# A change to a kernel

A Trainium2 kernel in raw Bass. Each change is traced through the code before it is run; then its result is given, and at the end why.

## The inputs

From the reference program:

~~~python
kernel_name = 'mk_decoder_postln_d1_seqx_r8_eb86b8'
~~~

The reference program's inputs, by name, type and shape:

~~~text
x: float32 [8, 128, 512]
ctx_4096: float32 [8, 128, 512]
mask_1x1xSxS2_ff0: float32 [1, 1, 128, 128]
L0_attn_w_in: float32 [1284, 512]
L0_attn_conv_w: float32 [768, 4]
L0_attn_conv_b: float32 [768]
L0_attn_A_log: float32 [4]
L0_attn_D: float32 [4]
L0_attn_dt_bias: float32 [4]
L0_attn_w_out: float32 [512, 512]
L0_attn_ln1_w: float32 [512]
L0_attn_ln2_w: float32 [512]
L0_attn_gate_w: float32 [1792, 512]
L0_attn_up_w: float32 [1792, 512]
L0_attn_down_w: float32 [512, 1792]
L0_xattn_Wq: float32 [4096, 512]
L0_xattn_Wk: float32 [1024, 512]
L0_xattn_Wv: float32 [1024, 512]
L0_xattn_Wo: float32 [512, 4096]
L0_xattn_q_norm_w: float32 [128]
L0_xattn_k_norm_w: float32 [128]
L0_ffn_router_w: float32 [4, 512]
L0_ffn_A: float32 [4, 16, 512]
L0_ffn_B: float32 [4, 512, 16]
~~~

## The kernel

This version passes the check below. Parts that the changes do not touch are left out, as marked.

~~~python
from contextlib import ExitStack
import concourse.bass as bass
from concourse import mybir
B, L, DM = 8, 128, 512
P = 128
KT = DM // P
HALF = 4
NTOK = HALF * L
NH, DSTATE, DCONV = 4, 128, 4
NCONV = 6
NPIECE = NCONV + NH
INTER = 1792
MLP_IT = INTER // (2 * P)
GROUPS, GH, HD = 8, 4, 128
# ... lines 15 to 18 left out
def build_program(nc, x, ctx_t, mask, consts, fold_in, chan, rows, w_dt, w_in, w_out, w_gu, w_dn,
# ... lines 20 to 27 left out
    with ctx:
# ... lines 29 to 134 left out
        n_ssq, n_var, n_rstd, n_x = sem("n_ssq"), sem("n_var"), sem("n_rstd"), sem("n_x")
# ... lines 136 to 158 left out
        o_mm, o_add = sem("o_mm"), sem("o_add")
# ... lines 160 to 200 left out
        def kv_bank(g, n, j):
            return bank[2 + j % 2] if isinstance(g, int) and g == n == 0 else bank[2]
# ... lines 203 to 205 left out
        def _(sp_eng):
# ... lines 207 to 257 left out
            sp_eng.wait_ge(n_x, 16)
# ... lines 259 to 267 left out
            with sp_eng.Fori(1, MLP_IT - 1) as c:
                next_mlp(c)
            sp_eng.wait_ge(gu_l, 4 * MLP_IT)
            sp_eng.dma_start(raw_a[:, :], w_q[0]).then_inc(ld_q, 16)
            sp_eng.wait_ge(dn_l, 2 * MLP_IT)
# ... lines 273 to 275 left out
            sp_eng.wait_ge(n_x, 24)
# ... lines 277 to 289 left out
            with sp_eng.Fori(0, GROUPS - 1) as g:
                next_group(g)
            for b in range(B):
                sp_eng.wait_ge(n_x, 33 + b)
# ... lines 294 to 296 left out
        def _(pe):
            mm = nc.tensor.matmul
            def mm3(o, l_hi, l_lo, r_hi, r_lo, first, last):
                mm(o, l_hi, r_hi, start=first, stop=False)
                mm(o, l_hi, r_lo, start=False, stop=False)
                return mm(o, l_lo, r_hi, start=False, stop=last)
            def norm_t(i, banks):
                pe.wait_ge(n_x, i + 1)
# ... lines 305 to 366 left out
            def out_step(b):
# ... lines 368 to 371 left out
                elif b:
                    pe.wait_ge(o_add, b if b < 6 else b - 1)
# ... lines 374 to 425 left out
            for i in range(8, 12):
                norm_t(i, tb)
                out_step(i - 4)
            norm_t(12, tb)
            pe.wait_ge(y1_done, 8)
            def gu_step(c, k, n, turn=None):
                m_i = 2 * n + k
                pe.wait_ge(gu_l, 4 * c + 2 * k + 2)
                if not (isinstance(c, int) and 4 * c + m_i < 2):
                    pe.wait_ge(h_done, 4 * c + m_i - 1)
                tok = slice(n * NTOK, (n + 1) * NTOK)
                for which in range(2):
                    if which and turn is not None:
                        norm_t(turn, tb)
                    o = bank[(2, 4)[m_i % 2] + which]
                    for kk in range(KT):
                        c0 = GU_COL + (2 * k + which) * 512 + kk * P
                        t = mm3(o[:, :], w_hi[:, c0:c0 + P], w_lo[:, c0:c0 + P],
                                act_hi[:, kk, tok], act_lo[:, kk, tok], kk == 0, kk == KT - 1)
                t.then_inc(gu_mm, 1)
            def dn_step(c, b):
                pe.wait_ge(hlo_done, 4 * c + 2 * (b // HALF) + 2)
                if b == 0:
                    pe.wait_ge(dn_l, 2 * c + 2)
                if b == 0:
                    pe.wait_ge(o_add, 8 + 8 * c)
                elif b >= 2:
                    pe.wait_ge(o_add, 8 + 8 * c + b - 1)
                tok = slice(b * L, (b + 1) * L)
                for k in range(2):
                    c0 = DN_COL + k * 512
                    t = mm3(bank[6 + b % 2][:, :], h_hi[:, k, tok], h_lo[:, k, tok],
                            w_hi[:, c0:c0 + 512], w_lo[:, c0:c0 + 512], k == 0, k == 1)
                t.then_inc(o_mm, 1)
            def kv_step(g, n, j):
                i = 8 * g + 4 * n + j
                pe.wait_ge(wkv_l, 2 * g + 2)
                if isinstance(g, int) and g == n == 0:
                    if j >= 2:
                        pe.wait_ge(kraw_done, j - 1)
                else:
                    pe.wait_ge(kraw_done, i)
                tok = slice((4 * n + j) * L, (4 * n + j + 1) * L)
                for k in range(KT):
                    c0 = WKV_COL + k * 256
                    t = mm3(kv_bank(g, n, j)[:, 0:256], ctx_hi[:, k, tok], ctx_lo[:, k, tok],
                            w_hi[:, c0:c0 + 256], w_lo[:, c0:c0 + 256], k == 0, k == KT - 1)
                t.then_inc(kv_mm, 1)
            def mlp_step(c):
                first, last = (isinstance(c, int) and c == x for x in (0, MLP_IT - 1))
                if first:
                    pe.wait_ge(n_lo, 12)
                gu_step(c, 0, 0)
                if first:
                    norm_t(13, tb)
                    norm_t(14, tb)
                gu_step(c, 1, 0, 15 if first else None)
                if first:
                    pe.wait_ge(n_lo, 16)
                gu_step(c, 0, 1)
                gu_step(c, 1, 1)
                for b in range(B):
                    dn_step(c, b)
                    if last and b >= 3:
                        if b < 7:
                            norm_t(13 + b, tb)
                            if b == 3:
                                pe.wait_ge(h_done, 4 * MLP_IT - 1)
                            kv_step(0, 0, b - 3)
                        else:
# ... lines 496 to 502 stand in the diff
                pe.wait_ge(wq_l, 4 * g + h + 1)
                r = 5 * n + h
                wait_bank(g, r)
                tok = slice(n * NTOK, (n + 1) * NTOK)
                for k in range(KT):
                    c0 = WQ_COL[h] + k * P
                    t = mm3(bank[r % 2][:, :], w_hi[:, c0:c0 + P], w_lo[:, c0:c0 + P],
                            act_hi[:, k, tok], act_lo[:, k, tok], k == 0, k == KT - 1)
                t.then_inc(q_mm, 1)
            def wait_bank(g, r):
                pr = (r - 2) % 10
                gg = g if r >= 2 else g - 1
                if isinstance(gg, int) and gg < 0:
                    return
                n, hh = pr // 5, pr % 5
                if hh < 4:
                    pe.wait_ge(q_ev, 8 * gg + 4 * n + hh + 1)
                else:
                    pe.wait_ge(kt_ev, 2 * gg + n + 1)
            def qs_step(g, n):
                u = 2 * g + n
                pe.wait_ge(qp_done, 4 * u + 4)
                if not (isinstance(g, int) and u == 0):
                    pe.wait_ge(qv_done, u)
                mm(bank[7][:, 0:GH * 16], fold[:, :], qpart[:, n, :], start=True, stop=True).then_inc(qs_mm, 1)
            def kt_step(g, n):
                pe.wait_ge(kn_done, 2 * g + n + 1)
                wait_bank(g, 5 * n + 4)
                for j in range(HALF):
                    t = nc.tensor.transpose(bank[(5 * n + 4) % 2][:, j * P:(j + 1) * P], kraw[:, j, :], ident)
                t.then_inc(kt_mm, 1)
            def s_step(g, jj):
                n, j = jj // HALF, jj % HALF
                t_i = 8 * g + jj
                pe.wait_ge(q_ev, 8 * g + 4 * n + 4)
                pe.wait_ge(kt_ev, 2 * g + n + 1)
                if not (isinstance(g, int) and t_i == 0):
                    pe.wait_ge(s_done, t_i)
                tok = slice(j * L, (j + 1) * L)
                for h in range(GH):
                    t = mm(bank[3][:, h * L:(h + 1) * L], q_t[:, n, h, tok], k_t[:, n, tok],
                           start=True, stop=True)
                t.then_inc(s_mm, 1)
            def pt_step(g, jj):
                t_i = 8 * g + jj
                pe.wait_ge(p_norm, t_i + 1)
                if not (isinstance(g, int) and t_i == 0):
                    pe.wait_ge(ptlo_done, t_i)
                for h in range(GH):
                    t = nc.tensor.transpose(bank[4][:, h * L:(h + 1) * L], pb[:, jj % 2, h, :], ident)
                t.then_inc(pt_mm, 1)
            def pv_step(g, jj):
                t_i = 8 * g + jj
                pe.wait_ge(ptlo_done, t_i + 1)
                if not (isinstance(g, int) and t_i == 0):
                    pe.wait_ge(otlo_done, t_i)
                n, j = jj // HALF, jj % HALF
                mm3(bank[5][:, :], v_hi[:, n, j, :], v_lo[:, n, j, :], pt_hi[:, :], pt_lo[:, :], True, True)\
                    .then_inc(pv_mm, 1)
            def d_step(g, jj):
                t_i = 8 * g + jj
                pe.wait_ge(otlo_done, t_i + 1)
                if not (isinstance(g, int) and t_i == 0):
                    pe.wait_ge(d_add, t_i)
                for h in range(GH):
                    hs = slice(h * L, (h + 1) * L)
                    c0 = WO_COL[h]
                    if jj == 0:
                        pe.wait_ge(wo_l, 4 * g + h + 1)
                    t = mm3(bank[6][:, :], ot_hi[:, hs], ot_lo[:, hs], w_hi[:, c0:c0 + 512],
# ... lines 573 to 600 left out
            pe.wait_ge(o_add, 8 + 8 * MLP_IT)
# ... lines 602 to 609 left out
            with pe.Fori(0, GROUPS - 1) as g:
# ... lines 611 to 625 left out
            def f_norm_t(i):
                pe.wait_ge(n_x, i + 1)
# ... lines 628 to 652 left out
            def last_slot(jj, fill):
                if jj < 7:
                    s_step(last, jj + 1)
                for step, b in fill:
                    step(b)
                pt_step(last, jj)
                d_step(last, jj - 1)
                pv_step(last, jj)
            last = GROUPS - 1
            for jj in range(1, 4):
                slot(last, jj, lead=False)
# ... lines 664 to 672 left out
            d_step(last, 7)
# ... lines 674 to 689 left out
        def _(act):
            A = nc.scalar.activation
            def square(i):
                if i < 8:
                    act.wait_ge(ld_x[i], 16)
                else:
                    act.wait_ge(o_add, i - 7)
# ... lines 697 to 824 left out
            def wout_hi(k):
                if k == 0:
                    act.wait_ge(ld_wout, 16)
                    act.wait_ge(in_mm, 14)
                A(w_hi[:, OUT_COL + k * 512:OUT_COL + (k + 1) * 512], raw_b[:, k * 512:(k + 1) * 512],
                  ACT.Copy).then_inc(wout_h, 1)
            wout_hi(0)
            wout_hi(1)
            conv_silu(11)
            y_split(3)
            in_evac(16)
            wout_hi(2)
            wout_hi(3)
            in_evac(17)
            in_evac(18)
            in_evac(19)
            x_evac(4)
            decay(4)
            x_evac(5)
            decay(5)
            tb = (bank[0], bank[1])
            def gu_hi(c, i):
                act.wait_ge(ld_gu, 16 * c + 16)
                if isinstance(c, int) and c == 0:
                    act.wait_ge(in_mm, 20)
                else:
                    act.wait_ge(gu_mm, 4 * c)
                A(w_hi[:, GU_COL + i * 512:GU_COL + (i + 1) * 512], raw_a[:, i * 512:(i + 1) * 512],
                  ACT.Copy).then_inc(gu_h, 1)
            def dn_hi(c, i):
                act.wait_ge(ld_dn, 16 * c + 16)
                if not (isinstance(c, int) and c == 0):
                    act.wait_ge(o_mm, 8 + 8 * c)
                A(w_hi[:, DN_COL + i * 512:DN_COL + (i + 1) * 512], raw_b[:, i * 512:(i + 1) * 512],
                  ACT.Copy).then_inc(dn_h, 1)
            gu_hi(0, 0)
            square(8)
            y_split(4)
            x_evac(6)
            decay(6)
            gu_hi(0, 1)
            square(9)
            y_split(5)
            x_evac(7)
            decay(7)
            gu_hi(0, 2)
            square(10)
            y_split(6)
            gu_hi(0, 3)
            y_split(7)
            for i in range(8, 12):
                square(i + 3)
                norm_hi(i, tb)
            square(15)
            norm_hi(12, tb)
            def silu(c, m_i):
                act.wait_ge(gu_mm, 4 * c + m_i + 1)
                if not (isinstance(c, int) and 4 * c + m_i < 2):
                    act.wait_ge(h_done, 4 * c + m_i - 1)
                A(sg[:, m_i % 2, :], bank[(2, 4)[m_i % 2]][:, :], ACT.Silu).then_inc(silu_done, 1)
            def h_split(c, m_i):
                act.wait_ge(h_done, 4 * c + m_i + 1)
                if not (isinstance(c, int) and c == 0):
                    act.wait_ge(o_mm, 8 + 8 * c - 4 + 4 * (m_i // 2))
                k, n = m_i % 2, m_i // 2
                A(h_hi[:, k, n * NTOK:(n + 1) * NTOK], hb[:, m_i % 2, :], ACT.Copy).then_inc(hhi_done, 1)
            def ctx_split(i):
                act.wait_ge(ld_ctx[i % 2], 16 * (i // 2 + 1))
                if i == 0:
                    act.wait_ge(o_mm, 8)
                    act.wait_ge(n_x, 16)
# ... lines 896 to 902 stand in the diff
                        norm_hi(13, tb)
                        norm_hi(14, tb)
                    h_split(c, m_i)
                    if m_i == 0:
                        dn_hi(c, 0)
# ... lines 908 to 916 stand in the diff
                        wkv_hi(0, 0)
                        wkv_hi(0, 1)
                if not last:
                    for i in range(4):
                        gu_hi(c + 1, i)
            def wkv_hi(g, i):
                act.wait_ge(ld_kv, 16 * g + 16)
                if isinstance(g, int) and g == 0:
                    act.wait_ge(o_mm, 8)
                else:
                    act.wait_ge(kv_mm, 8 * g)
                A(w_hi[:, WKV_COL + i * 512:WKV_COL + (i + 1) * 512], raw_b[:, i * 512:(i + 1) * 512],
                  ACT.Copy).then_inc(wkv_h, 1)
            def wq_hi(g, h):
                act.wait_ge(ld_q, 16 * g + 16)
                if isinstance(g, int) and g == 0:
                    act.wait_ge(*((o_mm, 8) if h < 2 else (gu_mm, 4 * MLP_IT)))
                else:
                    act.wait_ge(q_mm, 8 * g - 4 + h + 1)
                A(w_hi[:, WQ_COL[h]:WQ_COL[h] + 512], raw_a[:, h * 512:(h + 1) * 512],
                  ACT.Copy).then_inc(wq_h, 1)
            def wo_hi(g, h):
                act.wait_ge(ld_o, 16 * g + 16)
                if isinstance(g, int) and g == 0:
                    act.wait_ge(o_mm, 8 + 8 * MLP_IT)
                else:
                    act.wait_ge(d_mm, 8 * g)
# ... lines 944 to 950 stand in the diff
                i = 8 * g + 4 * n + h
                act.wait_ge(q_mm, i + 1)
                if not (isinstance(g, int) and i < 2):
                    act.wait_ge(qtr_done, i - 1)
                A(q2[:, h % 2, :], bank[(5 * n + h) % 2][:, :], ACT.Square).then_inc(qsq_done, 1)
                if not (isinstance(g, int) and 8 * g + 4 * n < 8):
                    act.wait_ge(s_mm, 8 * g + 4 * n - 4)
                A(q_t[:, n, h, :], bank[(5 * n + h) % 2][:, :], ACT.Copy).then_inc(q_ev, 1)
            def kv_evac(g, n, j):
                i = 8 * g + 4 * n + j
                act.wait_ge(kv_mm, i + 1)
                if not (isinstance(g, int) and i == 0):
                    act.wait_ge(ksq_done, i)
                if j == 0 and not (isinstance(g, int) and 2 * g + n == 0):
                    act.wait_ge(kvar_done, 2 * g + n)
                A(junk[:, 0:HD], kv_bank(g, n, j)[:, 0:HD], ACT.Square, accum_out=kv[:, 0, j:j + 1])\
                    .then_inc(ksq_done, 1)
                if not (isinstance(g, int) and 8 * g + 4 * n < 8):
                    act.wait_ge(pv_mm, 8 * g + 4 * n - 4 + max(0, j - 1))
                A(v_hi[:, n, j, :], kv_bank(g, n, j)[:, HD:2 * HD], ACT.Copy).then_inc(vhi_done, 1)
            def kt_evac(g, n):
                u = 2 * g + n
                act.wait_ge(kt_mm, u + 1)
                if isinstance(g, int) and u == 0:
                    act.wait_ge(setup_p, 1)
                if not (isinstance(g, int) and u < 2):
                    act.wait_ge(s_mm, 8 * g + 4 * n - 3)
                A(k_t[:, n, :], bank[(5 * n + 4) % 2][:, :], ACT.Copy, scale=qk_w[:, 0:1]).then_inc(kt_ev, 1)
            def softmax_exp(g, jj):
                t_i = 8 * g + jj
                act.wait_ge(max_done, t_i + 1)
                for h in range(GH):
                    t = A(pb[:, jj % 2, h, :], pb[:, jj % 2, h, :], ACT.Exp, bias=nmax[:, jj % 2, h:h + 1],
                          accum_out=psum_[:, jj % 2, h:h + 1])
                t.then_inc(p_exp, 1)
            def pt_evac(g, jj):
                act.wait_ge(pt_mm, 8 * g + jj + 1)
                if not (isinstance(g, int) and 8 * g + jj == 0):
                    act.wait_ge(pv_mm, 8 * g + jj)
                A(pt_hi[:, :], bank[4][:, :], ACT.Copy).then_inc(pthi_done, 1)
            def ot_evac(g, jj):
                act.wait_ge(pv_mm, 8 * g + jj + 1)
                if not (isinstance(g, int) and 8 * g + jj == 0):
                    act.wait_ge(d_mm, 8 * g + jj)
                A(ot_hi[:, :], bank[5][:, :], ACT.Copy).then_inc(othi_done, 1)
            def slot(g, jj, lead=True, refill=True):
                n, j = jj // HALF, jj % HALF
                pg, pn = (g, 1) if n == 0 else (g + 1, 0)
                if j == 0:
                    kv_evac(pg, pn, 0)
                if j < 3:
                    q_evac(pg, pn, j + 1)
                    kv_evac(pg, pn, j + 1)
                else:
                    kt_evac(pg, pn)
                    if lead:
                        q_evac(g + 1, n, 0)
                pt_evac(g, jj)
                softmax_exp(*((g, jj + 1) if j < 3 else (pg, 4 * pn)))
                if refill and jj in WQ_SLOT:
                    for h in WQ_SLOT[jj]:
                        wq_hi(g + 1, h)
                if jj == 0 and not (isinstance(g, int) and g == 0):
                    for h in range(GH):
                        wo_hi(g, h)
                if refill and jj == 2:
                    wkv_hi(g + 1, 0)
                    wkv_hi(g + 1, 1)
                ot_evac(g, jj)
            def ln_apply(i):
                act.wait_ge(n_b, i - 15)
                A(res[:, i - 16, :], res[:, i - 16, :], ACT.Identity, bias=lnb[:, i - 16:i - 15],
                  scale=rstd[:, i:i + 1]).then_inc(n_x, 1)
# ... lines 1024 to 1041 left out
            with act.Fori(0, GROUPS - 1) as g:
# ... lines 1043 to 1051 left out
            def last_norm(b):
                act.wait_ge(n_rstd, 33 + b)
                act.wait_ge(mr_done, b + 1)
                A(res[:, b, :], res[:, b, :], ACT.Identity, bias=mr[:, b:b + 1], scale=rstd[:, 32 + b:33 + b])\
                    .then_inc(n_x, 1)
# ... lines 1057 to 1065 left out
            def ln2_apply(i):
                act.wait_ge(n_b, 9 + i - 27)
                A(res[:, i - 24, :], res[:, i - 24, :], ACT.Identity, bias=lnb[:, i - 24:i - 23],
                  scale=rstd[:, i:i + 1]).then_inc(n_x, 1)
# ... lines 1070 to 1083 left out
            last = GROUPS - 1
            for jj in range(1, 4):
                slot(last, jj, lead=False, refill=False)
            def last_slot(jj, apply, tiles):
# ... lines 1088 to 1091 left out
                pt_evac(last, jj)
                if jj < 7:
                    softmax_exp(last, jj + 1)
# ... lines 1095 to 1097 left out
                ot_evac(last, jj)
# ... lines 1099 to 1119 left out
        def _(pool):
# ... lines 1121 to 1140 left out
            TT(diag_d[:, :, :], row_sb[:, 2 * DM + NH:2 * DM + 2 * NH].unsqueeze(2).to_broadcast([P, NH, L]),
               ident.unsqueeze(1).to_broadcast([P, NH, L]), ALU.mult).then_inc(diag_done, 1)
            TT(qk_w[:, :], chan_sb[:, nq:nq + 1], chan_sb[:, nq + 1:nq + 2], ALU.mult).then_inc(setup_p, 1)
            for p in range(2, 6):
                win_rest(p)
            def decay_in(b):
                pool.wait_ge(dt_done, b // HALF + 1)
                if b == 0:
                    pool.wait_ge(ld_small[6], 16)
                if b >= 2:
                    pool.wait_ge(em_done, b - 1)
                    pool.wait_ge(cum_mm, b - 1)
                TT(md[:, b % 2, :, :], dt_sb[:, b * NH:(b + 1) * NH].unsqueeze(2).to_broadcast([P, NH, L]),
                   tri.unsqueeze(1).to_broadcast([P, NH, L]), ALU.mult).then_inc(md_done, 1)
            def decay_out(b):
                pool.wait_ge(exp_done, b + 1)
                TT(em[:, b % 2, :, :], em[:, b % 2, :, :], md[:, b % 2, :, :], ALU.mult).then_inc(em_done, 1)
            def y_rest(b):
                pool.wait_ge(yhi_done, b + 1)
                lo(y_lo[:, b % 4, :, :], yb[:, b % 2, :, :], y_hi[:, b % 4, :, :], ylo_done)
            for i in range(4, 8):
                rsqrt(i)
                win_rest(i + 2)
            decay_in(0)
            decay_in(1)
            def wout_rest(k):
                pool.wait_ge(wout_h, k + 1)
                s = slice(OUT_COL + k * 512, OUT_COL + (k + 1) * 512)
                lo(w_lo[:, s], raw_b[:, k * 512:(k + 1) * 512], w_hi[:, s], wout_l)
            decay_out(0)
            decay_in(2)
            decay_out(1)
            decay_in(3)
            decay_out(2)
            y_rest(0)
            decay_out(3)
            y_rest(1)
            decay_in(4)
            y_rest(2)
            wout_rest(0)
            wout_rest(1)
            decay_in(5)
            y_rest(3)
            wout_rest(2)
            wout_rest(3)
            def gu_rest(c, i):
                pool.wait_ge(gu_h, 4 * c + i + 1)
                s = slice(GU_COL + i * 512, GU_COL + (i + 1) * 512)
                lo(w_lo[:, s], raw_a[:, i * 512:(i + 1) * 512], w_hi[:, s], gu_l)
            def dn_rest(c, i):
                pool.wait_ge(dn_h, 2 * c + i + 1)
                s = slice(DN_COL + i * 512, DN_COL + (i + 1) * 512)
                lo(w_lo[:, s], raw_b[:, i * 512:(i + 1) * 512], w_hi[:, s], dn_l)
            decay_out(4)
            decay_in(6)
            decay_out(5)
            decay_in(7)
            gu_rest(0, 0)
            y_rest(4)
            decay_out(6)
            rsqrt(8)
            y_rest(5)
            decay_out(7)
            gu_rest(0, 1)
            rsqrt(9)
            gu_rest(0, 2)
            y_rest(6)
            rsqrt(10)
            y_rest(7)
            gu_rest(0, 3)
            for i in range(11, 16):
# ... lines 1212 to 1221 stand in the diff
                    tok = slice(n * NTOK, (n + 1) * NTOK)
                    lo(h_lo[:, k, tok], hb[:, m_i % 2, :], h_hi[:, k, tok], hlo_done)
# ... lines 1224 to 1231 stand in the diff
                        wq_rest(0, 1)
                        wkv_rest(0, 0)
                        wkv_rest(0, 1)
                if not last:
                    for i in range(4):
                        gu_rest(c + 1, i)
            def wkv_rest(g, i):
                pool.wait_ge(wkv_h, 2 * g + i + 1)
                s = slice(WKV_COL + i * 512, WKV_COL + (i + 1) * 512)
                lo(w_lo[:, s], raw_b[:, i * 512:(i + 1) * 512], w_hi[:, s], wkv_l)
            def wq_rest(g, h):
                pool.wait_ge(wq_h, 4 * g + h + 1)
                s = slice(WQ_COL[h], WQ_COL[h] + 512)
                lo(w_lo[:, s], raw_a[:, h * 512:(h + 1) * 512], w_hi[:, s], wq_l)
            def wo_rest(g, h):
                pool.wait_ge(wo_h, 4 * g + h + 1)
# ... lines 1248 to 1254 stand in the diff
                u = 2 * g + n
                pool.wait_ge(qv_done, u + 1)
                if not (isinstance(g, int) and u < 2):
                    pool.wait_ge(s_done, 4 * u - 4)
                TT(qr[:, 4 * n:4 * n + 4, :].rearrange("p h j -> p (h j)"),
                   qv[:, 4 * n:4 * n + 4, :].rearrange("p h j -> p (h j)"), pow_m[:, 0:4 * HALF], ALU.pow)\
                    .then_inc(qr_done, 1)
            def q_rsqrt_part(ready, h0, h1, done):
                pool.wait_ge(ready, 1)
                TT(qr[:, h0:h1, :].rearrange("p h j -> p (h j)"), qv[:, h0:h1, :].rearrange("p h j -> p (h j)"),
                   pow_m[:, 0:(h1 - h0) * HALF], ALU.pow).then_inc(done, 1)
            def k_rsqrt(g, n):
                pool.wait_ge(kvar_done, 2 * g + n + 1)
                if not (isinstance(g, int) and 2 * g + n == 0):
                    pool.wait_ge(kn_done, 2 * g + n)
                TT(kv[:, 2, :], kv[:, 1, :], pow_m[:, 0:HALF], ALU.pow).then_inc(kr_done, 1)
            def p_scale(g, jj):
                pool.wait_ge(p_rec, 8 * g + jj + 1)
                TT(pb[:, jj % 2, :, :], pb[:, jj % 2, :, :],
                   prec[:, jj % 2, :].unsqueeze(2).to_broadcast([P, GH, L]), ALU.mult).then_inc(p_norm, 1)
            def slot(g, jj, refill=True):
                n, j = jj // HALF, jj % HALF
                pg, pn = (g, 1) if n == 0 else (g + 1, 0)
                if j == 2:
                    k_rsqrt(pg, pn)
                p_scale(*((g, jj + 1) if j < 3 else (pg, 4 * pn)))
                if j == 2:
                    q_rsqrt(pg, pn)
                if refill and jj in WQ_SLOT:
                    for h in WQ_SLOT[jj]:
                        wq_rest(g + 1, h)
                if jj == 0 and not (isinstance(g, int) and g == 0):
                    for h in range(GH):
                        wo_rest(g, h)
                if refill and jj == 2:
                    wkv_rest(g + 1, 0)
                    wkv_rest(g + 1, 1)
            for i in range(16, 24):
                rsqrt(i)
                if i in (19, 20):
                    wq_rest(0, i - 17)
            k_rsqrt(0, 0)
            q_rsqrt_part(qva_done, 0, 3, qra_done)
            q_rsqrt_part(qv_done, 3, 4, qr_done)
            wo_rest(0, 0)
            wo_rest(0, 1)
            wo_rest(0, 2)
            p_scale(0, 0)
            wo_rest(0, 3)
            slot(0, 0)
            with pool.Fori(0, GROUPS - 1) as g:
                for jj in range(1, 8):
                    slot(g, jj)
                slot(g + 1, 0, refill=False)
            last = GROUPS - 1
            for jj in range(1, 4):
                slot(last, jj, refill=False)
                rsqrt(23 + jj)
            for jj in range(4, 8):
                if jj < 7:
                    p_scale(last, jj + 1)
                if jj > 4:
                    rsqrt(22 + jj)
            def dl_sum(k):
                pool.wait_ge(dl_cp, k + 1)
                b = BY_ACT[k]
                TT(res[:, b, :], res[:, b, :], xn[:, k, :], ALU.add).then_inc(dl_pool, 1)
            rsqrt(30)
            rsqrt(31)
            dl_sum(0)
# ... lines 1325 to 1329 left out
        def _(dve):
# ... lines 1331 to 1342 left out
            def rms_x(i):
# ... lines 1344 to 1348 left out
                STT(xn[:, i % 2, :], res[:, i % 8, :], rstd[:, i:i + 1],
                    row_sb[:, i // 8 * DM:(i // 8 + 1) * DM], ALU.mult, ALU.mult).then_inc(n_x, 1)
# ... lines 1351 to 1426 left out
            def add_res(i, b, o):
                dve.wait_ge(o_mm, i + 1)
                TT(res[:, b, :], res[:, b, :], bank[o][:, :], ALU.add).then_inc(o_add, 1)
# ... lines 1430 to 1456 left out
            dt_out(1)
            conv(8)
            att_mul(2)
            y_out(1)
            conv(9)
            att_mul(3)
            y_out(2)
            conv(10)
            y_out(3)
            conv(11)
            add_res(0, 0, OUT_BANK[0])
            att_mul(4)
            rms_var(8)
            att_mul(5)
            y_out(4)
            add_res(1, 1, OUT_BANK[1])
            rms_x(8)
            rms_var(9)
            att_mul(6)
            y_out(5)
            add_res(2, 2, OUT_BANK[2])
            rms_x(9)
            rms_var(10)
            att_mul(7)
            y_out(6)
            add_res(3, 3, OUT_BANK[3])
            y_out(7)
            rms_x(10)
            rms_var(11)
            norm_lo(8, tb)
            add_res(4, 4, OUT_BANK[4])
            rms_x(11)
            rms_var(12)
            norm_lo(9, tb)
            add_res(5, 5, OUT_BANK[5])
            rms_var(13)
            norm_lo(10, tb)
            rms_x(12)
            add_res(6, 6, OUT_BANK[6])
            rms_var(14)
            norm_lo(11, tb)
            rms_x(13)
            add_res(7, 7, OUT_BANK[7])
            rms_var(15)
            norm_lo(12, tb)
            rms_x(14)
            def ln_stats(i):
                b = i % 8
                n = i - 15 - sum(32 + x < i for x in BY_ACT)
                if n >= 3:
                    dve.wait_ge(n_mv, n - 2)
                V.bn_stats(bst[:, n % 2, :], res[:, b, :]).then_inc(n_bn, 1)
                dve.wait_ge(n_bn, n)
                V.bn_aggr(mv[:, i, :], bst[:, n % 2, :]).then_inc(n_mv, 1)
                dve.wait_ge(n_mv, n)
                TS(var[:, i:i + 1], mv[:, i, 1:2], EPS, None, ALU.add).then_inc(n_var, 1)
            def ln_bias(i):
                dve.wait_ge(n_rstd, i + 1)
                STT(lnb[:, i % 8:i % 8 + 1], mv[:, i, 0:1], -1.0, rstd[:, i:i + 1], ALU.mult, ALU.mult)\
                    .then_inc(n_b, 1)
            def ctx_rest(i):
                dve.wait_ge(cx_h, i + 1)
                cs = slice(i % 2 * 512, (i % 2 + 1) * 512)
                lo(ctx_lo[:, i // 2, cs], raw_b[:, 1024 + i % 2 * 512:1536 + i % 2 * 512],
                   ctx_hi[:, i // 2, cs], cx_l)
            def v_rest(g, n, j):
                i = 8 * g + 4 * n + j
                dve.wait_ge(vhi_done, i + 1)
                lo(v_lo[:, n, j, :], kv_bank(g, n, j)[:, HD:2 * HD], v_hi[:, n, j, :], vlo_done)
                if j == 0 and not (isinstance(g, int) and 2 * g + n == 0):
# ... lines 1527 to 1533 stand in the diff
                    if not (isinstance(c, int) and 4 * c + m_i < 2):
                        dve.wait_ge(hlo_done, 4 * c + m_i - 1)
                    TT(hb[:, m_i % 2, :], sg[:, m_i % 2, :], bank[(3, 5)[m_i % 2]][:, :], ALU.mult)\
                        .then_inc(h_done, 1)
                    if first:
                        if m_i == 0:
                            norm_lo(13, tb)
# ... lines 1541 to 1554 stand in the diff
                        dve.wait_ge(o_add, 9 + 8 * c + b)
                        ln_stats(16 + b)
                        if b >= 1:
                            ln_bias(15 + b)
                        if 3 <= b < 7:
                            v_rest(0, 0, b - 3)
# ... lines 1561 to 1567 stand in the diff
                dve.wait_ge(ksq_done, 8 * g + 4 * n + 4)
                if not (isinstance(g, int) and g == n == 0):
                    dve.wait_ge(kr_done, 2 * g + n)
                TS(kv[:, 1, :], kv[:, 0, :], 1.0 / HD, EPS, ALU.mult, ALU.add).then_inc(kvar_done, 1)
            def k_norm(g, n):
                dve.wait_ge(kr_done, 2 * g + n + 1)
                dve.wait_ge(kraw_done, 8 * g + 4 * n + 4)
                TT(kraw[:, :, :], kraw[:, :, :], kv[:, 2, :].unsqueeze(2).to_broadcast([P, HALF, HD]), ALU.mult)\
                    .then_inc(kn_done, 1)
            def q_part(g, n, h):
                i = 8 * g + 4 * n + h
                dve.wait_ge(qsq_done, i + 1)
                if not (isinstance(g, int) and i == 0):
                    dve.wait_ge(qp_done, i)
                V.transpose(q2t[:, :], q2[:, h % 2, :]).then_inc(qtr_done, 1)
                dve.wait_ge(qtr_done, i + 1)
                V.tensor_reduce(qpart[:, n, h * 16:(h + 1) * 16], q2t[:, :].rearrange("p (t d) -> p t d", d=32),
                                X, ALU.add).then_inc(qp_done, 1)
            def q_var(g, n):
                u = 2 * g + n
                dve.wait_ge(qs_mm, u + 1)
                if not (isinstance(g, int) and u < 2):
                    dve.wait_ge(qr_done, u - 1)
                for tb in range(4):
                    rows_ = slice(32 * tb, 32 * tb + 32)
                    t = TS(qv[rows_, 4 * n:4 * n + 4, :].rearrange("p h j -> p (h j)"),
                           bank[7][rows_, 0:GH * 16].rearrange("p (c t) -> p c t", t=4)[:, :, tb],
                           HD * EPS, None, ALU.add)
                t.then_inc(qv_done, 1)
            def q_var_part(ready, h0, h1, done):
                dve.wait_ge(ready, 1)
                for tb in range(4):
                    rows_ = slice(32 * tb, 32 * tb + 32)
                    t = TS(qv[rows_, h0:h1, :].rearrange("p h j -> p (h j)"),
                           bank[7][rows_, h0 * 16:h1 * 16].rearrange("p (c t) -> p c t", t=4)[:, :, tb],
                           HD * EPS, None, ALU.add)
                t.then_inc(done, 1)
            def softmax_max(g, jj):
                n, j = jj // HALF, jj % HALF
                t_i = 8 * g + jj
                dve.wait_ge(s_mm, t_i + 1)
                dve.wait_ge(qr_done, 2 * g + n + 1)
                if not (isinstance(g, int) and t_i < 2):
                    dve.wait_ge(pt_mm, t_i - 1)
                for h in range(GH):
                    t = STT(pb[:, jj % 2, h, :], bank[3][:, h * L:(h + 1) * L], qr[:, 4 * n + h, j:j + 1],
                            mask_sb[:, :], ALU.mult, ALU.add)
                t.then_inc(s_done, 1)
                dve.wait_ge(s_done, t_i + 1)
                V.tensor_reduce(nmax[:, jj % 2, :], pb[:, jj % 2, :, :], X, ALU.max, negate=True)\
                    .then_inc(max_done, 1)
            def softmax_rec(g, jj):
                dve.wait_ge(p_exp, 8 * g + jj + 1)
                V.reciprocal(prec[:, jj % 2, :], psum_[:, jj % 2, :]).then_inc(p_rec, 1)
            def pt_rest(g, jj):
                dve.wait_ge(pthi_done, 8 * g + jj + 1)
                lo(pt_lo[:, :], bank[4][:, :], pt_hi[:, :], ptlo_done)
            def ot_rest(g, jj):
                dve.wait_ge(othi_done, 8 * g + jj + 1)
                lo(ot_lo[:, :], bank[5][:, :], ot_hi[:, :], otlo_done)
            def add_out(g, jj):
                t_i = 8 * g + jj
                dve.wait_ge(d_mm, t_i + 1)
                TT(res[:, jj, :], res[:, jj, :], bank[6][:, :], ALU.add).then_inc(d_add, 1)
            def slot(g, jj, lead=True, before=True):
                n, j = jj // HALF, jj % HALF
                pg, pn = (g, 1) if n == 0 else (g + 1, 0)
                turn = (g, jj + 1) if j < 3 else (pg, 4 * pn)
                if j == 0:
                    v_rest(pg, pn, 0)
                if not before:
# ... lines 1639 to 1674 left out
            dve.wait_ge(n_x, 24)
# ... lines 1676 to 1679 left out
            with dve.Fori(0, GROUPS - 1) as g:
# ... lines 1681 to 1683 left out
            def ln2(i):
                b = i % 8
                dve.wait_ge(n_rstd, i + 1)
                TS(res[:, b, :], res[:, b, :], mv[:, i, 0:1], rstd[:, i:i + 1], ALU.subtract, ALU.mult).then_inc(n_x, 1)
# ... lines 1688 to 1742 left out
            last = GROUPS - 1
            def last_slot(jj):
                ot_rest(last, jj - 1)
                if jj == 4:
                    ln2(26)
                if jj < 7:
                    softmax_max(last, jj + 1)
                else:
                    dve.wait_ge(d_add, 8 * last + 6)
                    ln_stats(29)
                    gates_rank(0)
                pt_rest(last, jj)
                if jj > 4 and jj < 7:
                    dve.wait_ge(d_add, 8 * last + jj - 1)
                    ln_stats(22 + jj)
                if jj < 7:
                    softmax_rec(last, jj + 1)
                else:
                    gates_mid(0)
                    ln_bias(29)
                    ot_rest(last, 7)
                add_out(last, jj - 1)
                if jj > 4 and jj < 7:
                    ln_bias(22 + jj)
            for jj in range(1, 4):
                slot(last, jj, lead=False)
                b = jj - 1
                dve.wait_ge(d_add, 8 * last + b + 1)
# ... lines 1771 to 1775 left out
            dve.wait_ge(d_add, 8 * last + 7)
            ln_stats(30)
            ln_bias(30)
            add_out(last, 7)
# ... lines 1780 to 1801 left out
def kernel(x, ctx_4096, mask_1x1xSxS2_ff0, L0_attn_w_in, L0_attn_conv_w, L0_attn_conv_b, L0_attn_A_log,
# ... lines 1803 to 1816 left out
    w_gu = np.stack([gate.reshape(MLP_IT, 2, P, 512), up.reshape(MLP_IT, 2, P, 512)], 2)
# ... lines 1818 to 1823 left out
    arrays = {
# ... lines 1825 to 1837 left out
        "w_gu": w_gu.transpose(0, 3, 1, 2, 4).reshape(MLP_IT, P, 2048),
        "w_dn": a(L0_attn_down_w).T.reshape(MLP_IT, 2, P, DM).transpose(0, 2, 1, 3).reshape(MLP_IT, P, 1024),
# ... lines 1840 to 1854 left out
~~~

## The check

Each version is built for the chip and then run in the instruction-level simulator with its race detector on. The run must end, and the outputs must be finite and agree with the reference within bounds. A version can fail by a data race, a semaphore race, a deadlock, NaN or inf, wrong values, a read of memory that it has not written, or a refusal by the build. The simulator fills memory that was never written with NaN and refuses most reads of bytes that still belong to an earlier tile.

## Change 1, to the kernel above

~~~diff
--- before.py
+++ after.py
@@ -496,7 +496,8 @@
                             pe.wait_ge(h_done, 4 * MLP_IT)
                             norm_t(20, (bank[4], bank[5]))
             mlp_step(0)
-            with pe.Fori(1, MLP_IT - 1) as c:
+            mlp_step(1)
+            with pe.Fori(2, MLP_IT - 1) as c:
                 mlp_step(c)
             mlp_step(MLP_IT - 1)
             def q_step(g, n, h):
@@ -896,7 +897,7 @@
                 A(ctx_hi[:, i // 2, i % 2 * 512:(i % 2 + 1) * 512],
                   raw_b[:, 1024 + i % 2 * 512:1536 + i % 2 * 512], ACT.Copy).then_inc(cx_h, 1)
             def mlp_step(c):
-                first, last = (isinstance(c, int) and c == x for x in (0, MLP_IT - 1))
+                first, second, last = (isinstance(c, int) and c == x for x in (0, 1, MLP_IT - 1))
                 for m_i in range(4):
                     silu(c, m_i)
                     if first and m_i == 0:
@@ -908,9 +909,12 @@
                         dn_hi(c, 1)
                         if first:
                             norm_hi(15, tb)
-                    if first:
-                        ctx_split(2 * m_i)
-                        ctx_split(2 * m_i + 1)
+                    if first and m_i == 2:
+                        ctx_split(0)
+                        ctx_split(1)
+                    if second and m_i < 3:
+                        ctx_split(2 * m_i + 2)
+                        ctx_split(2 * m_i + 3)
                     if last and m_i == 1:
                         wq_hi(0, 0)
                         wq_hi(0, 1)
@@ -944,7 +948,8 @@
                 A(w_hi[:, WO_COL[h]:WO_COL[h] + 512], raw_b[:, h * 512:(h + 1) * 512], ACT.Copy)\
                     .then_inc(wo_h, 1)
             mlp_step(0)
-            with act.Fori(1, MLP_IT - 1) as c:
+            mlp_step(1)
+            with act.Fori(2, MLP_IT - 1) as c:
                 mlp_step(c)
             mlp_step(MLP_IT - 1)
             def q_evac(g, n, h):
@@ -1212,10 +1217,10 @@
                 rsqrt(i)
             def add_x(b):
                 pool.wait_ge(ld_xre[b // HALF], 16)
-                pool.wait_ge(n_x, 9 + b)
+                pool.wait_ge(o_add, 17 + b)
                 TT(res[:, b, :], res[:, b, :], xre[:, b, :], ALU.add).then_inc(x_add, 1)
             def mlp_step(c):
-                first, last = (isinstance(c, int) and c == x for x in (0, MLP_IT - 1))
+                second, last = (isinstance(c, int) and c == x for x in (1, MLP_IT - 1))
                 for m_i in range(4):
                     k, n = m_i % 2, m_i // 2
                     pool.wait_ge(hhi_done, 4 * c + m_i + 1)
@@ -1224,8 +1229,8 @@
                     if m_i == 0:
                         dn_rest(c, 0)
                         dn_rest(c, 1)
-                    if first and m_i:
-                        for b in ((), (0, 1), (2, 3, 4), (5, 6, 7))[m_i]:
+                    if second and m_i < 3:
+                        for b in ((0, 1), (2, 3, 4), (5, 6, 7))[m_i]:
                             add_x(b)
                     if last and m_i == 1:
                         wq_rest(0, 0)
@@ -1248,7 +1253,8 @@
                 s = slice(WO_COL[h], WO_COL[h] + 512)
                 lo(w_lo[:, s], raw_b[:, h * 512:(h + 1) * 512], w_hi[:, s], wo_l)
             mlp_step(0)
-            with pool.Fori(1, MLP_IT - 1) as c:
+            mlp_step(1)
+            with pool.Fori(2, MLP_IT - 1) as c:
                 mlp_step(c)
             mlp_step(MLP_IT - 1)
             def q_rsqrt(g, n):
@@ -1527,7 +1533,7 @@
                     dve.wait_ge(kt_mm, 2 * g + n)
                 V.tensor_copy(kraw[:, j, :], kv_bank(g, n, j)[:, 0:HD]).then_inc(kraw_done, 1)
             def mlp_step(c):
-                first, last = (isinstance(c, int) and c == x for x in (0, MLP_IT - 1))
+                first, second, last = (isinstance(c, int) and c == x for x in (0, 1, MLP_IT - 1))
                 for m_i in range(4):
                     dve.wait_ge(silu_done, 4 * c + m_i + 1)
                     dve.wait_ge(gu_mm, 4 * c + m_i + 1)
@@ -1541,14 +1547,14 @@
                             rms_x(15)
                             norm_lo(14, tb)
                             norm_lo(15, tb)
-                        if m_i < 3:
-                            ctx_rest(2 * m_i)
-                            ctx_rest(2 * m_i + 1)
+                        if m_i == 2:
+                            ctx_rest(0)
+                            ctx_rest(1)
+                    if second and m_i < 3:
+                        ctx_rest(2 * m_i + 2)
+                        ctx_rest(2 * m_i + 3)
                 for b in range(B):
-                    if first:
-                        if b == 4:
-                            ctx_rest(6)
-                            ctx_rest(7)
+                    if second:
                         dve.wait_ge(x_add, b + 1)
                     add_res(8 + 8 * c + b, b, 6 + b % 2)
                     if last:
@@ -1561,7 +1567,8 @@
                         if 2 <= b < 6:
                             norm_lo(14 + b, tb)
             mlp_step(0)
-            with dve.Fori(1, MLP_IT - 1) as c:
+            mlp_step(1)
+            with dve.Fori(2, MLP_IT - 1) as c:
                 mlp_step(c)
             mlp_step(MLP_IT - 1)
             def k_var(g, n):
~~~

### Trace

**Step 1. The hunks in order.**
- PE: `mlp_step(1)` is peeled, and `pe.Fori` now starts at 2.
- ACT `mlp_step`: gains `second`. `ctx_split(0..1)` now run at c=0, m_i=2, and `ctx_split(2..7)` at c=1, m_i=0..2. These touch `ctx_hi`, raw_b[:, 1024:2048], `ld_ctx` and `cx_h`.
- ACT loop: peeled in the same way.
- Pool `add_x`: the wait changes from `n_x, 9 + b` to `o_add, 17 + b`. It touches `res`, `xre` and `x_add`.
- Pool `mlp_step`: `add_x` moves from c=0, m_i=1..3 to c=1, m_i=0..2.
- Pool loop: peeled.
- DVE `mlp_step`: `ctx_rest` follows the ACT move. The wait on `x_add` moves from c=0 to c=1.
- DVE loop: peeled.

**Step 2. Trip counts after peeling.** INTER is 1792, so MLP_IT = 1792 // 256 = 7. The old sequence was 0, Fori 1..5, 6. The new one is 0, 1, Fori 2..5, 6. All four compute engines change alike. With c a Python int 1, guards such as `isinstance(c, int) and 4 * c + m_i < 2` evaluate 4 < 2, which is false, so the waits stay. `4 * c` for c=1 is 4, the value that the loop gave. Nothing is lost or doubled by the peel.

**Step 3. ACT and DVE context pieces.** On ACT, c=0 gives i=0,1 at m_i=2. At c=1, 2*m_i+2 and 2*m_i+3 give (2,3), (4,5), (6,7). DVE runs `ctx_rest` in the same grouping, each with `dve.wait_ge(cx_h, i + 1)`. Every index 0..7 appears once on each engine, in order. ACT reaches `ctx_split` at m_i before the next `silu`, and DVE reaches `ctx_rest` after its multiply, so neither waits on something behind itself here.

Is raw_b[:, 1024:2048] overwritten in between by the down weights? `dn_hi` reads raw_b columns i*512 for i=0,1, that is 0..1023, so the regions are disjoint. The first use of `ctx_hi` on PE is `kv_step(0, 0, 0)` in the last step, c=6, after all of this.

**Step 4. Loads of the later context pieces.** `act.wait_ge(ld_ctx[i % 2], 16 * (i // 2 + 1))` needs the SP queue to have issued them. Could SP sit on a context load while the c=1 gate/up load stands behind it? The SP lines 259 to 267, where those loads and the first `next_mlp` may stand, are left out. The order is unknown, and nothing is concluded from it.

**Step 5. Numbering of `o_add`.** `add_res(i, b, o)` waits `o_mm, i + 1`, adds into `res[:, b, :]` and then does `.then_inc(o_add, 1)`. The calls are:
- `add_res(0, ...)` to `add_res(7, ...)` bring `o_add` to 8.
- c=0: `add_res(8 + b, b, ...)` for b=0..7 brings it to 9..16, so block b is finished at 9 + b.
- c=1: `add_res(16 + b, ...)` brings it to 17..24, so block b is finished at 17 + b.

The passing lines agree: DVE itself waits `o_add, 9 + 8 * c + b` right after the add of (c, b). PE's final wait is 8 + 8*7 = 64, which equals 8 + 56 adds. So 17 + b counts the addition of the second MLP step, not that of the first.

**Step 6. Who needs whom at c=1.** Pool at c=1, m_i=0 does its `hhi_done` wait, `lo(h_lo...)`, then `dn_rest(1, 0)` and `dn_rest(1, 1)`. It then enters `add_x(0)`, with `pool.wait_ge(o_add, 17 + b)` = 17. DVE's step 1 block loop reads:

`if second: dve.wait_ge(x_add, b + 1)`
`add_res(8 + 8 * c + b, b, 6 + b % 2)`

For b=0, DVE waits `x_add` >= 1 before the add that would take `o_add` from 16 to 17. `x_add` is raised in the printed code only by `add_x`, whose instruction stands behind the wait for 17. Each waits on the other. Might another increment of `o_add` supply the 17th? The numbering of step 5 accounts for all 64 with `add_res` alone, so there is no spare one.

**Step 7. Where the engines actually stop.** Pool is in order. Blocked in `add_x(0)`, it never writes `h_lo` for m_i=1. Its count of `hlo_done` is 4 from c=0 plus 1, so 5. DVE at c=1, m_i=2 waits `hlo_done, 4*1 + 2 - 1` = 5, which is met. At m_i=3 it waits for 6, which is never reached. So DVE stops even before its block loop.

PE's `dn_step(1, 0)` needs `hlo_done` >= 4 + 0 + 2 = 6 and stops too, so no `o_mm` 17 arrives and no 17th add can follow. There are thus three separate reasons why `o_add` stays at 16. ACT's `silu` and `h_split` run on until m_i=3 of c=1, where `h_split` wants `h_done` 8, which DVE never gives.

**Step 8. The remaining place: ordering of `res`.** Dropping `n_x, 9 + b` for an `o_add` wait of at least 17 would leave the reads by `rms_x` well behind, since DVE issues them before the later adds. This is moot, because the wait never releases. The earlier part of the program up to c=0 shows no new unordered access: at c=0 DVE adds into `res` without Pool touching it, and Pool's first `add_x` is in c=1.

**Step 9. Weighing.** The cycle over `o_add` and `x_add`, tightened by `hlo_done`, does not depend on timing: Pool cannot pass `add_x(0)` on any schedule. The SP order of step 4 is open, but could only lead to the same kind of stop. Nothing met before it races on the printed lines. The forecast is that the run stalls in the second MLP step with Pool waiting for `o_add` 17, and the check reports a deadlock.

Verdict before the run: it deadlocks (chance of passing: 2 in 100).

### Result

The version deadlocked.

~~~text
DeadlockException: Deadlock detected!
simulate(): machine quiescent with 7 timeline(s) still parked — deadlock:
  Core 0: PL waits for DVE, DVE waits for PL.
  The program has branches, so an instruction said to be still to come may never run.
  Core 0: PL is stuck at I-4043 (TensorTensor, kernel.py:1221): o_add (Sem197) is 16 and must be >= 17. DVE I-4780 (TensorTensor, kernel.py:1435) would add 1, but comes 2 instructions after I-4777, where DVE is stuck; 23 more instructions would add to it.
  Core 0: DVE is stuck at I-4777 (TensorTensor, kernel.py:1542): hlo_done (Sem203) is 5 and must be >= 6. PL I-4048 (TensorTensor, kernel.py:1128) would add 1, but comes 3 instructions after I-4043, where PL is stuck; 10 more instructions would add to it.
  Core 0: PE is stuck at I-1115 (EventSemaphore, just before kernel.py:300): hlo_done (Sem203) is 5 and must be >= 6. PL I-4048 (TensorTensor, kernel.py:1128) would add 1, but comes 3 instructions after I-4043, where PL is stuck; 10 more instructions would add to it.
  Core 0: ACT is stuck at I-3183 (EventSemaphore, just before kernel.py:891): h_done (Sem201) is 7 and must be >= 8. DVE I-4777 (TensorTensor, kernel.py:1542) would add 1, but DVE is stuck at it; 8 more instructions would add to it.
  Core 0: SP is stuck at I-5740 (FusedRegOps, just before kernel.py:250): dn_l (Sem160) is 4 and must be >= 6. PL I-4095 (TensorTensor, kernel.py:1128) would add 1, but comes 27 instructions after I-4043, where PL is stuck; 3 more instructions would add to it.
~~~

## Trying a fix

Step 6 names the fault: Pool is stuck in `add_x(0)` with `o_add` at 16 while 17 is wanted, and DVE's 17th add needs `x_add` first. By step 5's count, the moved addition must follow the first MLP step's add of its block, `9 + b`.

~~~diff
--- before.py
+++ after.py
@@ -1218,5 +1218,5 @@
             def add_x(b):
                 pool.wait_ge(ld_xre[b // HALF], 16)
-                pool.wait_ge(o_add, 17 + b)
+                pool.wait_ge(o_add, 9 + b)
                 TT(res[:, b, :], res[:, b, :], xre[:, b, :], ALU.add).then_inc(x_add, 1)
             def mlp_step(c):
~~~

`9 + b` is reached by adds at c=0, none of which needs `x_add`, so Pool passes and DVE's next add of each block still waits for it. DVE stopped at m_i=3 of c=1, behind `ctx_rest(7)`, so the context loads already work. The remaining risk is a left-out line that reuses `xre` and relied on the additions ending in the first step. That seems small. Chance of passing: 88 in 100.

The patched version passed the check.

The run confirms that the addition fits between the first and the second MLP step's add of its block; nothing was run on a chip. The patch cures the fault and gives up no part of the change: the additions stay in the second step. The forecast's remark on `xre` is a guess at left-out lines. That the context loads arrived does not alone prove `raw_b` safe, though the simulator found no race. No other printed wait needs mending.

## Why change 1 failed

A wait must not count an increment that stands behind it. The rule follows from the code and the message. Before the change `n_x, 9 + b` was met ahead of the first MLP adds, and `x_add` held DVE's c=0 add behind Pool's. A chip would hang too, as the Trainium skill's page "Debugging Trainium Hangs" lists unsatisfiable semaphore waits as a cause; not run.

The trace in hindsight. The forecast was right. Step 6 decided it, on the numbering in step 5, and step 7 gave the actual parking places of DVE, PE and ACT.

Step 9 claims more than the printed lines show about the left-out SP lines: "could only lead to the same kind of stop". A context load issued too early could also overwrite `raw_b` while `ctx_rest` still reads it, a race. Step 4 rightly left that order open. The patched version keeps the same context schedule and passed, so no such fault showed in the simulator.

To carry over. When a wait is put on a running counter, number that counter's increments and check that the awaited one does not itself stand, directly or through another engine, behind the instruction that waits or behind later work of its queue.
